# Rescheduled PSUM bank assignment and engine order in a raw-Bass multi-head attention kernel, with constant-fed warm-up and a merged normalise step

A Trainium2 kernel in raw Bass, reviewed for correctness before it was run.

## The reference

~~~python
import numpy as np
import jax
import jax.numpy as jnp
def _softmax(x, axis=-1):
    return jax.nn.softmax(x, axis=axis)
def _gelu(x):
    return jax.nn.gelu(x, approximate=True)
def _silu(x):
    return jax.nn.silu(x)
def _sigmoid(x):
    return jax.nn.sigmoid(x)
def _layernorm(x, axis=-1, eps=1e-05):
    m = jnp.mean(x, axis=axis, keepdims=True)
    v = jnp.var(x, axis=axis, keepdims=True)
    return (x - m) / jnp.sqrt(v + eps)
def _scatter_add(tgt, idx, src, axis=0):
    return tgt.at[idx].add(src)
def _segment_sum(src, seg, n):
    return jax.ops.segment_sum(src, seg, n)
kernel_name = 'mk_conv_seq_d1_conv_nchw512_r4_7d25ea'
def setup_inputs(seed: int=0):
    np.random.seed(seed)
    _w = jnp.asarray
    def _rec_inputs():
        import jax
        import jax.numpy as jnp
        _gk = jax.random.key(seed)
        x = -0.0002928 + 1 * jax.random.normal(jax.random.fold_in(_gk, 1), (2, 128, 16, 16), jnp.float32)
        return x
    x = _rec_inputs()
    def _L0_conv_setup():
        import jax, jax.numpy as jnp
        import numpy as np
        C = 128
        NUM_HEADS = 8
        def _attention(x, Wq, bq, Wk, bk, Wv, bv, gamma):
            B, Cc, H, W = x.shape
            h = NUM_HEADS
            d = Cc // h
            N = H * W
            xf = x.reshape(B, Cc, N)
            q = jnp.einsum('oc,bcn->bon', Wq, xf) + bq[None, :, None]
            k = jnp.einsum('oc,bcn->bon', Wk, xf) + bk[None, :, None]
            v = jnp.einsum('oc,bcn->bon', Wv, xf) + bv[None, :, None]
            q = q.reshape(B, h, d, N)
            k = k.reshape(B, h, d, N)
            v = v.reshape(B, h, d, N)
            energy = jnp.einsum('bhdi,bhdj->bhij', q, k)
            attn = jax.nn.softmax(energy, axis=-1)
            out = jnp.einsum('bhij,bhdj->bhdi', attn, v)
            out = out.reshape(B, Cc, H, W)
            return gamma[0] * out + x
        key = jax.random.key(seed)
        ks = jax.random.split(key, 7)
        B, H, W = (2, 16, 16)
        s = 1.0 / np.sqrt(C)
        x = jax.random.normal(ks[0], (B, C, H, W), dtype=jnp.float32)
        Wq = jax.random.normal(ks[1], (C, C), dtype=jnp.float32) * s
        bq = jnp.zeros((C,), dtype=jnp.float32)
        Wk = jax.random.normal(ks[2], (C, C), dtype=jnp.float32) * s
        bk = jnp.zeros((C,), dtype=jnp.float32)
        Wv = jax.random.normal(ks[3], (C, C), dtype=jnp.float32) * s
        bv = jnp.zeros((C,), dtype=jnp.float32)
        gamma = jnp.array([0.5], dtype=jnp.float32)
        return {'x': x, 'Wq': Wq, 'bq': bq, 'Wk': Wk, 'bk': bk, 'Wv': Wv, 'bv': bv, 'gamma': gamma}
    _L0_conv_all = _L0_conv_setup()
    _L0_conv_in = {k: v for k, v in _L0_conv_all.items() if k in ('Wq', 'bq', 'Wk', 'bk', 'Wv', 'bv', 'gamma')}
    del _L0_conv_all
    return {'x': x, 'L0_conv_Wq': _L0_conv_in['Wq'], 'L0_conv_bq': _L0_conv_in['bq'], 'L0_conv_Wk': _L0_conv_in['Wk'], 'L0_conv_bk': _L0_conv_in['bk'], 'L0_conv_Wv': _L0_conv_in['Wv'], 'L0_conv_bv': _L0_conv_in['bv'], 'L0_conv_gamma': _L0_conv_in['gamma']}
def reference(x, L0_conv_Wq, L0_conv_bq, L0_conv_Wk, L0_conv_bk, L0_conv_Wv, L0_conv_bv, L0_conv_gamma):
    import jax
    import jax.numpy as jnp
    def _L0_conv_ref(x, Wq, bq, Wk, bk, Wv, bv, gamma):
        import jax, jax.numpy as jnp
        import numpy as np
        C = 128
        NUM_HEADS = 8
        def _attention(x, Wq, bq, Wk, bk, Wv, bv, gamma):
            B, Cc, H, W = x.shape
            h = NUM_HEADS
            d = Cc // h
            N = H * W
            xf = x.reshape(B, Cc, N)
            q = jnp.einsum('oc,bcn->bon', Wq, xf) + bq[None, :, None]
            k = jnp.einsum('oc,bcn->bon', Wk, xf) + bk[None, :, None]
            v = jnp.einsum('oc,bcn->bon', Wv, xf) + bv[None, :, None]
            q = q.reshape(B, h, d, N)
            k = k.reshape(B, h, d, N)
            v = v.reshape(B, h, d, N)
            energy = jnp.einsum('bhdi,bhdj->bhij', q, k)
            attn = jax.nn.softmax(energy, axis=-1)
            out = jnp.einsum('bhij,bhdj->bhdi', attn, v)
            out = out.reshape(B, Cc, H, W)
            return gamma[0] * out + x
        return _attention(x, Wq, bq, Wk, bk, Wv, bv, gamma)
    def _gn(v, G=32, eps=1e-05):
        B_, C_, H_, W_ = v.shape
        g = v.reshape(B_, G, C_ // G, H_, W_)
        m = jnp.mean(g, axis=(2, 3, 4), keepdims=True)
        s = jnp.var(g, axis=(2, 3, 4), keepdims=True)
        return ((g - m) / jnp.sqrt(s + eps)).reshape(v.shape)
    def _ln_c(v, eps=1e-06):
        m = jnp.mean(v, axis=1, keepdims=True)
        s = jnp.var(v, axis=1, keepdims=True)
        return (v - m) / jnp.sqrt(s + eps)
    def _ln_t(v, eps=1e-05):
        m = jnp.mean(v, axis=-1, keepdims=True)
        s = jnp.var(v, axis=-1, keepdims=True)
        return (v - m) / jnp.sqrt(s + eps)
    def _to_tokens(v):
        B_, C_, H_, W_ = v.shape
        return v.reshape(B_, C_, H_ * W_).transpose(0, 2, 1)
    def _from_tokens(t, like):
        B_, C_, H_, W_ = like.shape
        return t.transpose(0, 2, 1).reshape(B_, C_, H_, W_)
    x = _L0_conv_ref(x, L0_conv_Wq, L0_conv_bq, L0_conv_Wk, L0_conv_bk, L0_conv_Wv, L0_conv_bv, L0_conv_gamma)
    return x
_drawn_inputs = setup_inputs
def setup_inputs(seed=0):
    import zlib
    import numpy as np
    out = dict(_drawn_inputs(seed))
    spreads = {'L0_conv_bq': (0.0, 0.1), 'L0_conv_bk': (0.0, 0.1), 'L0_conv_bv': (0.0, 0.1)}
    factors = {}
    for name, (base, spread) in spreads.items():
        noise = np.random.default_rng([zlib.crc32(name.encode()), seed]).standard_normal(out[name].shape)
        drawn = base * np.exp(spread * noise) if base else spread * noise
        out[name] = jnp.asarray(drawn.astype(out[name].dtype))
    for name, factor in factors.items():
        out[name] = (out[name] * factor).astype(out[name].dtype)
    return out
~~~

## The kernel before

This version passed the check below.

~~~python
import concourse.bass as bass
from concourse import mybir
from contextlib import ExitStack
B, C, HW = 2, 128, 256
HEADS, D = 8, 16
Q = 32
HPC = 128 // Q
AHEAD = 6
GROUPS = HEADS // HPC
CHUNKS = B * GROUPS
NH = HPC * CHUNKS
T = HW // 128
SLOTS = 3
WARM = 6
BQ, BK, BK_LO, BK_H1, IS_LO, IS_HI, BV, GAMMA, HEAD = 0, 2, 4, 6, 8, 9, 10, 11, 12
PARAMS = 16
def build(nc, first, second, third, out):
    f32, f32r, bf16 = mybir.dt.float32, mybir.dt.float32r, mybir.dt.bfloat16
    ACT, ALU, AX = mybir.ActivationFunctionType, mybir.AluOpType, mybir.AxisListType
    IDENT = ACT.Identity
    with ExitStack() as ctx:
        def sb(name, shape, dt=f32):
            return ctx.enter_context(nc.sbuf_tensor(name, shape, dt))
        def ps(name, shape):
            return ctx.enter_context(nc.psum_tensor(name, shape, f32))
        def sem(name):
            return ctx.enter_context(nc.semaphore(name))
        first_sb = sb("first_sb", [128, 256 + HW + PARAMS])
        second_sb = sb("second_sb", [128, 256 + HW])
        third_sb = sb("third_sb", [128, 256])
        x_sb = [t[:, 256:256 + HW] for t in (first_sb, second_sb)]
        wqk_sb = [t[:, 0:256].rearrange("p (n o) -> p n o", n=2) for t in (first_sb, second_sb)]
        par_sb = first_sb[:, 256 + HW:256 + HW + PARAMS]
        wv_sb, id_sb = third_sb[:, 0:128], third_sb[:, 128:256]
        id_r = sb("id_r", [128, 128], f32r)
        junk = sb("junk", [128, Q], bf16)
        warm = sb("warm", [128, 1])
        q_hh = sb("q_hh", [128, CHUNKS, HW], f32r)
        q_lo = sb("q_lo", [128, CHUNKS, HW], f32r)
        q_ls = sb("q_ls", [128, CHUNKS, HW], f32r)
        k_tmp = sb("k_tmp", [128, CHUNKS, HW], f32r)
        k_hl = sb("k_hl", [128, CHUNKS, HW], f32r)
        k_h1 = sb("k_h1", [128, CHUNKS, HW], f32r)
        k_of = sb("k_of", [128, NH, HW], f32r)
        v_sb = sb("v_sb", [128, B * T, HEADS, 2 * D])
        rowmax = sb("rowmax", [128, CHUNKS, HPC, T])
        shift = sb("shift", [128, CHUNKS, T, HPC, Q], f32r)
        p_sb = sb("p_sb", [128, 2, HPC, T, HW])
        o_sb = sb("o_sb", [128, CHUNKS, HW])
        rden = sb("rden", [128, CHUNKS, T, HPC])
        o_t = sb("o_t", [128, B, T, HEADS, D])
        gbv = sb("gbv", [128, 1])
        xg = sb("xg", [C, B, HW])
        y_sb = sb("y_sb", [C, B, HW])
        banks = [ps(f"bank{n}", [128, 512]) for n in range(8)]
        s_ps = banks[0:SLOTS]
        e_ps = banks[SLOTS:2 * SLOTS]
        m_ps, o_ps = banks[6], banks[7]
        y_ps = [banks[b][:, 0:HW] for b in range(B)]
        q_ps = [banks[n][:, 0:HW] for n in (3, 5, 7, 4)]
        k_ps = [banks[n][:, 0:HW] for n in (4, 6, 3, 5)]
        v_ps = banks[7]
        in_first, in_second, in_third = (sem(n) for n in ("in_first", "in_second", "in_third"))
        junk_set, ones_set, shift_zeroed, id_rounded = (
            sem(n) for n in ("junk_set", "ones_set", "shift_zeroed", "id_rounded"))
        q_projected, k_projected, v_projected = (sem(n) for n in ("q_projected", "k_projected", "v_projected"))
        q_hh_ready, q_lo_ready, q_ls_ready = (sem(n) for n in ("q_hh_ready", "q_lo_ready", "q_ls_ready"))
        k_tmp_ready, k_hl_ready, k_h1_ready = (sem(n) for n in ("k_tmp_ready", "k_hl_ready", "k_h1_ready"))
        k_of_ready, v_ready, gbv_ready, xg_ready = (sem(n) for n in ("k_of_ready", "v_ready", "gbv_ready", "xg_ready"))
        scored, maxed, shift_ready, shift_placed = (
            sem(n) for n in ("scored", "maxed", "shift_ready", "shift_placed"))
        head_scored, head_exped, chunk_summed, sums_copied = (
            sem(n) for n in ("head_scored", "head_exped", "chunk_summed", "sums_copied"))
        sums_turned, rden_ready, o_t_ready, image_turned, y_ready = (
            sem(n) for n in ("sums_turned", "rden_ready", "o_t_ready", "image_turned", "y_ready"))
        stored = [sem(f"stored{b}") for b in range(B)]
        def rows(g):
            return slice(Q * g, Q * g + Q)
        out_d = out.rearrange("b c h w -> b c (h w)")
        block = ctx.enter_context(nc.Block())
        @block.sync
        def _(sp):
            sp.dma_start(first_sb[:], first).then_inc(in_first, 16)
            sp.dma_start(second_sb[:], second).then_inc(in_second, 16)
            sp.dma_start(third_sb[:], third).then_inc(in_third, 16)
            for b in range(B):
                sp.wait_ge(y_ready, b + 1)
                sp.dma_start(out_d[b], y_sb[:, b]).then_inc(stored[b], 16)
            for b in range(B):
                sp.wait_ge(stored[b], 16)
        @block.gpsimd
        def _(pool):
            nc.gpsimd.memset(shift[:].bitcast(f32), 0.0).then_inc(shift_zeroed, 1)
            nc.gpsimd.memset(v_sb[:, :, :, D:2 * D], 1.0).then_inc(ones_set, 1)
            pool.wait_ge(in_first, 16)
            nc.gpsimd.tensor_tensor(gbv[:], par_sb[:, BV:BV + 1], par_sb[:, GAMMA:GAMMA + 1],
                                    ALU.mult).then_inc(gbv_ready, 1)
            pool.wait_ge(in_third, 16)
            nc.gpsimd.tensor_copy(id_r[:], id_sb[:]).then_inc(id_rounded, 1)
            pool.wait_ge(shift_zeroed, 1)
            def isolate(c):
                pool.wait_ge(k_hl_ready, c + 1)
                for g in range(HPC):
                    nc.gpsimd.tensor_scalar(k_of[:, HPC * c + g], k_hl[:, c].bitcast(f32),
                                            par_sb[:, HEAD + g:HEAD + g + 1], 1.0, ALU.mult,
                                            ALU.mult).then_inc(k_of_ready, 1)
            def negate(c):
                pool.wait_ge(maxed, HPC * (c + 1))
                nc.gpsimd.tensor_scalar(shift[:, c, :, :, D:D + 1],
                                        rowmax[:, c].rearrange("p g (t o) -> p t g o", o=1), -1.0, 1.0,
                                        ALU.mult, ALU.mult).then_inc(shift_ready, 1)
            def residual(b):
                pool.wait_ge((in_first, in_second)[b], 16)
                nc.gpsimd.tensor_scalar(xg[:, b], x_sb[b], 1.0, gbv[:], ALU.mult, ALU.add).then_inc(xg_ready, 1)
            isolate(0)
            negate(0)
            pool.wait_ge(gbv_ready, 1)
            isolate(1)
            negate(1)
            isolate(2)
            residual(0)
            negate(2)
            isolate(3)
            residual(1)
            negate(3)
        @block.scalar
        def _(act):
            act.wait_ge(junk_set, 1)
            nc.scalar.activation(warm[:], junk[:, 0:1], ACT.Exp)
            act.wait_ge(in_first, 16)
            def col(n):
                return par_sb[:, n:n + 1]
            def round_queries(c):
                act.wait_ge(q_projected, c + 1)
                nc.scalar.activation(q_hh[:, c], q_ps[c], IDENT, bias=col(BQ + c % GROUPS)).then_inc(q_hh_ready, 1)
            def round_keys(c):
                act.wait_ge(k_projected, c + 1)
                nc.scalar.activation(k_tmp[:, c], k_ps[c], IDENT, bias=col(BK_LO + c % GROUPS),
                                     scale=col(IS_LO)).then_inc(k_tmp_ready, 1)
            def keys_and_ones(c):
                act.wait_ge(k_hl_ready, c + 1)
                nc.scalar.activation(k_h1[:, c], k_ps[c], IDENT, bias=col(BK_H1 + c % GROUPS),
                                     scale=col(IS_HI)).then_inc(k_h1_ready, 1)
            def exp(n):
                c, g = n // HPC, n % HPC
                act.wait_ge(head_scored, n + 1)
                if c >= 2:
                    act.wait_ge(chunk_summed, c - 1)
                nc.scalar.activation(p_sb[:, c % 2, g].rearrange("p t n -> p (t n)"), e_ps[n % SLOTS][:],
                                     ACT.Exp).then_inc(head_exped, 1)
            def copy_sums(c):
                act.wait_ge(chunk_summed, c + 1)
                nc.scalar.activation(o_sb[:, c], o_ps[:, 0:HW], ACT.Copy).then_inc(sums_copied, 1)
            for c in range(CHUNKS):
                round_keys(c)
                round_queries(c)
                keys_and_ones(c)
            act.wait_ge(v_projected, 1)
            act.wait_ge(ones_set, 1)
            nc.scalar.activation(v_sb[:, :, :, 0:D].rearrange("p t h d -> p (t h) d"),
                                 v_ps[:].rearrange("p (n d) -> p n d", d=D), ACT.Copy).then_inc(v_ready, 1)
            for n in range(NH):
                exp(n)
                if n > HPC and n % HPC == 2:
                    copy_sums(n // HPC - 1)
            copy_sums(CHUNKS - 1)
        @block.vector
        def _(dve):
            nc.vector.memset(junk[:], 0.5).then_inc(junk_set, 1)
            dve.wait_ge(in_first, 16)
            def col(n):
                return par_sb[:, n:n + 1]
            def split_keys(c):
                dve.wait_ge(k_tmp_ready, c + 1)
                nc.vector.scalar_tensor_tensor(out=k_hl[:, c], in0=k_ps[c], scalar=col(BK + c % GROUPS),
                                               in1=k_tmp[:, c].bitcast(f32), op0=ALU.add,
                                               op1=ALU.subtract).then_inc(k_hl_ready, 1)
            def split_queries(c):
                dve.wait_ge(q_hh_ready, c + 1)
                nc.vector.scalar_tensor_tensor(out=q_lo[:, c], in0=q_ps[c], scalar=col(BQ + c % GROUPS),
                                               in1=q_hh[:, c].bitcast(f32), op0=ALU.add,
                                               op1=ALU.subtract).then_inc(q_lo_ready, 1)
            def maximum(n):
                dve.wait_ge(scored, n + 1)
                nc.vector.tensor_reduce(rowmax[:, n // HPC, n % HPC], s_ps[n % SLOTS][:].rearrange("p (t n) -> p t n", t=T),
                                        axis=AX.X, op=ALU.max).then_inc(maxed, 1)
            def place(c):
                dve.wait_ge(shift_placed, c + 1)
                dve.wait_ge(q_lo_ready, c + 1)
                nc.vector.scalar_tensor_tensor(out=q_ls[:, c], in0=q_lo[:, c].bitcast(f32), scalar=col(IS_HI),
                                               in1=m_ps[:, 0:HW], op0=ALU.mult,
                                               op1=ALU.add).then_inc(q_ls_ready, 1)
            def normalise(c):
                b, g = c // GROUPS, c % GROUPS
                sums = m_ps[:, HW:2 * HW].rearrange("p (t g d) -> p t g d", t=T, d=Q)
                dve.wait_ge(sums_turned, c + 1)
                nc.vector.reciprocal(rden[:, c], sums[:, :, :, D]).then_inc(rden_ready, 1)
                dve.wait_ge(rden_ready, c + 1)
                for t in range(T):
                    last = nc.vector.tensor_tensor(o_t[:, b, t, HPC * g:HPC * g + HPC], sums[:, t, :, 0:D],
                                            rden[:, c, t].rearrange("p (g o) -> p g o", o=1).to_broadcast([128, HPC, D]), ALU.mult)
                last.then_inc(o_t_ready, 1)
            def residual(b):
                dve.wait_ge(image_turned, b + 1)
                dve.wait_ge(xg_ready, b + 1)
                nc.vector.scalar_tensor_tensor(out=y_sb[:, b], in0=y_ps[b], scalar=col(GAMMA),
                                               in1=xg[:, b], op0=ALU.mult, op1=ALU.add).then_inc(y_ready, 1)
            split_keys(0)
            split_queries(0)
            maximum(0)
            split_keys(1)
            maximum(1)
            maximum(2)
            split_queries(1)
            maximum(3)
            split_keys(2)
            place(0)
            split_keys(3)
            split_queries(2)
            split_queries(3)
            for n in range(HPC, NH):
                maximum(n)
                if n % HPC == 0 and n > HPC:
                    place(n // HPC - 1)
                if n == NH - 2:
                    normalise(0)
            place(CHUNKS - 1)
            normalise(1)
            residual(0)
            normalise(2)
            normalise(3)
            residual(1)
        @block.tensor
        def _(pe):
            def mm(o, lhsT, rhs, start=True, stop=True):
                return nc.tensor.matmul(o, lhsT, rhs, start=start, stop=stop)
            def project_keys(c):
                if c == 2:
                    pe.wait_ge(q_lo_ready, 1)
                if c == 3:
                    pe.wait_ge(q_lo_ready, 2)
                mm(k_ps[c], wqk_sb[c % GROUPS][:, 1], x_sb[c // GROUPS]).then_inc(k_projected, 1)
            def project_queries(c):
                if c == 3:
                    pe.wait_ge(k_h1_ready, 1)
                mm(q_ps[c], wqk_sb[c % GROUPS][:, 0], x_sb[c // GROUPS]).then_inc(q_projected, 1)
            def score(n):
                c, g = n // HPC, n % HPC
                if n >= SLOTS:
                    pe.wait_ge(maxed, n + 1 - SLOTS)
                if g == 0:
                    pe.wait_ge(q_hh_ready, c + 1)
                    pe.wait_ge(k_hl_ready, c + 1)
                for t in range(T):
                    last = mm(s_ps[n % SLOTS][:, HW * t:HW * t + HW], q_hh[rows(g), c, 128 * t:128 * t + 128],
                              k_hl[rows(g), c])
                last.then_inc(scored, 1)
            def turn_shift(c):
                pe.wait_ge(shift_ready, c + 1)
                if c == 0:
                    pe.wait_ge(k_h1_ready, 2)
                    pe.wait_ge(id_rounded, 1)
                if c >= 3:
                    pe.wait_ge(o_t_ready, c - 2)
                for t in range(T):
                    last = mm(m_ps[:, 128 * t:128 * t + 128], shift[:, c, t].rearrange("p g r -> p (g r)"),
                              id_r[:])
                last.then_inc(shift_placed, 1)
            def score_shifted(n):
                c, g = n // HPC, n % HPC
                if g == 0:
                    pe.wait_ge(q_ls_ready, c + 1)
                    pe.wait_ge(k_h1_ready, c + 1)
                if n == 0:
                    pe.wait_ge(k_h1_ready, 3)
                if n == 1:
                    pe.wait_ge(q_lo_ready, 4)
                if n == 2:
                    pe.wait_ge(k_h1_ready, 4)
                if n >= SLOTS:
                    pe.wait_ge(head_exped, n + 1 - SLOTS)
                pe.wait_ge(k_of_ready, n + 1)
                for t in range(T):
                    o = e_ps[n % SLOTS][:, HW * t:HW * t + HW]
                    keys = slice(128 * t, 128 * t + 128)
                    mm(o, k_of[:, n, keys], q_hh[:, c], stop=False)
                    last = mm(o, k_h1[rows(g), c, keys], q_ls[rows(g), c], start=False)
                last.then_inc(head_scored, 1)
            def weigh(c):
                b, group = c // GROUPS, c % GROUPS
                pe.wait_ge(head_exped, HPC * c + HPC)
                pe.wait_ge(v_ready, 1)
                if c:
                    pe.wait_ge(sums_copied, c)
                for t in range(T):
                    for g in range(HPC):
                        last = mm(o_ps[rows(g), 0:HW], v_sb[:, T * b + t, HPC * group + g],
                                  p_sb[:, c % 2, g, t], start=(t == 0), stop=(t == T - 1))
                last.then_inc(chunk_summed, 1)
            def turn_sums(c):
                pe.wait_ge(sums_copied, c + 1)
                if c:
                    pe.wait_ge(o_t_ready, c)
                pe.wait_ge(q_ls_ready, min(c + 3, CHUNKS))
                for t in range(T):
                    last = nc.tensor.transpose(m_ps[:, HW + 128 * t:HW + 128 * t + 128],
                                               o_sb[:, c, 128 * t:128 * t + 128], id_sb)
                last.then_inc(sums_turned, 1)
            def turn_image(b):
                pe.wait_ge(o_t_ready, GROUPS * (b + 1))
                pe.wait_ge(maxed, NH)
                for t in range(T):
                    last = nc.tensor.transpose(y_ps[b][:, 128 * t:128 * t + 128],
                                               o_t[:, b, t].rearrange("p h d -> p (h d)"), id_sb)
                last.then_inc(image_turned, 1)
            pe.wait_ge(junk_set, 1)
            for n in range(WARM):
                mm(banks[0][0:Q, :], junk[:], junk[:, 0:1].to_broadcast([128, 512]))
            pe.wait_ge(in_first, 16)
            project_keys(0)
            project_queries(0)
            pe.wait_ge(in_second, 16)
            project_keys(1)
            score(0)
            score(1)
            project_queries(1)
            score(2)
            project_keys(2)
            score(3)
            project_queries(2)
            score(4)
            project_keys(3)
            project_queries(3)
            score(5)
            turn_shift(0)
            pe.wait_ge(in_third, 16)
            pe.wait_ge(q_lo_ready, 3)
            for n in range(B * T):
                last = mm(v_ps[:, 128 * n:128 * n + 128], x_sb[n // T][:, 128 * (n % T):128 * (n % T) + 128],
                          wv_sb)
            last.then_inc(v_projected, 1)
            for n in range(NH):
                c, g = n // HPC, n % HPC
                if g == HPC - 1 and c + 1 < CHUNKS:
                    turn_shift(c + 1)
                score_shifted(n)
                if n + AHEAD < NH:
                    score(n + AHEAD)
                if c and g == 1:
                    weigh(c - 1)
                if c >= 2 and g == 0:
                    turn_sums(c - 2)
                if n == NH - 2:
                    turn_image(0)
            turn_sums(CHUNKS - 2)
            weigh(CHUNKS - 1)
            turn_sums(CHUNKS - 1)
            turn_image(B - 1)
def kernel(x, L0_conv_Wq, L0_conv_bq, L0_conv_Wk, L0_conv_bk, L0_conv_Wv, L0_conv_bv, L0_conv_gamma):
    import numpy as np
    import concourse.bacc as bacc
    from concourse.bass_utils import run_bass_kernel_spmd
    def twice(a):
        a = np.asarray(a)
        a = a.reshape(a.shape[:-1] + (GROUPS, HPC, 1, D))
        return np.ascontiguousarray(np.broadcast_to(a, a.shape[:-2] + (2, D))).reshape(a.shape[:-4] + (GROUPS, 128))
    upper = (np.arange(128) % Q) < D
    par = np.zeros((128, PARAMS), np.float32)
    for g in range(GROUPS):
        par[:, BQ + g] = twice(L0_conv_bq)[g]
        par[:, BK + g] = twice(L0_conv_bk)[g]
        par[~upper, BK_LO + g] = twice(L0_conv_bk)[g][~upper]
        par[upper, BK_H1 + g] = twice(L0_conv_bk)[g][upper]
        par[~upper, BK_H1 + g] = 1.0
    par[~upper, IS_LO] = 1.0
    par[upper, IS_HI] = 1.0
    par[:, BV] = np.asarray(L0_conv_bv)
    par[:, GAMMA] = np.asarray(L0_conv_gamma)[0]
    par[np.arange(128), HEAD + np.arange(128) // Q] = 1.0
    wq_t, wk_t = twice(np.asarray(L0_conv_Wq).T), twice(np.asarray(L0_conv_Wk).T)
    x = np.asarray(x)
    image = [x[b].reshape(C, HW) for b in range(B)]
    arrays = {
        "first_dram": np.concatenate([wq_t[:, 0], wk_t[:, 0], image[0], par], axis=1),
        "second_dram": np.concatenate([wq_t[:, 1], wk_t[:, 1], image[1]], axis=1),
        "third_dram": np.concatenate([np.asarray(L0_conv_Wv).T, np.eye(128, dtype=np.float32)], axis=1),
    }
    nc = bacc.Bacc("TRN2", target_bir_lowering=False, num_devices=1)
    f32 = mybir.dt.float32
    args = [nc.dram_tensor(n, a.shape, f32, kind="ExternalInput").ap() for n, a in arrays.items()]
    out = nc.dram_tensor("out_dram", (B, C, 16, 16), f32, kind="ExternalOutput").ap()
    build(nc, *args, out)
    return run_bass_kernel_spmd(nc, [arrays], core_ids=[0]).results[0]["out_dram"]
~~~

## The change

The change reorders the attention pipeline so that the first shifted scores start sooner. The last chunk's projections move into the head loop, and the V projection moves to the bank that later holds shifts and turned sums. Warm-up operands come from built-in constants instead of a memset tile, one more warm-up matmul is issued, and each chunk's normalisation becomes one multiply over both token halves. Waits are re-derived for the new bank sharing.

~~~diff
--- before.py
+++ after.py
@@ -10,9 +10,9 @@
 CHUNKS = B * GROUPS
 NH = HPC * CHUNKS
 T = HW // 128
 SLOTS = 3
-WARM = 6
+WARM = 7
 BQ, BK, BK_LO, BK_H1, IS_LO, IS_HI, BV, GAMMA, HEAD = 0, 2, 4, 6, 8, 9, 10, 11, 12
 PARAMS = 16
 def build(nc, first, second, third, out):
     f32, f32r, bf16 = mybir.dt.float32, mybir.dt.float32r, mybir.dt.bfloat16
@@ -32,9 +32,8 @@
         wqk_sb = [t[:, 0:256].rearrange("p (n o) -> p n o", n=2) for t in (first_sb, second_sb)]
         par_sb = first_sb[:, 256 + HW:256 + HW + PARAMS]
         wv_sb, id_sb = third_sb[:, 0:128], third_sb[:, 128:256]
         id_r = sb("id_r", [128, 128], f32r)
-        junk = sb("junk", [128, Q], bf16)
         warm = sb("warm", [128, 1])
         q_hh = sb("q_hh", [128, CHUNKS, HW], f32r)
         q_lo = sb("q_lo", [128, CHUNKS, HW], f32r)
         q_ls = sb("q_ls", [128, CHUNKS, HW], f32r)
@@ -53,17 +52,17 @@
         xg = sb("xg", [C, B, HW])
         y_sb = sb("y_sb", [C, B, HW])
         banks = [ps(f"bank{n}", [128, 512]) for n in range(8)]
         s_ps = banks[0:SLOTS]
-        e_ps = banks[SLOTS:2 * SLOTS]
+        e_ps = [banks[5], banks[3], banks[4]]
         m_ps, o_ps = banks[6], banks[7]
         y_ps = [banks[b][:, 0:HW] for b in range(B)]
-        q_ps = [banks[n][:, 0:HW] for n in (3, 5, 7, 4)]
-        k_ps = [banks[n][:, 0:HW] for n in (4, 6, 3, 5)]
-        v_ps = banks[7]
+        q_ps = [banks[3][:, 0:HW], banks[5][:, 0:HW], banks[4][:, 0:HW], banks[7][:, HW:2 * HW]]
+        k_ps = [banks[4][:, 0:HW], banks[7][:, 0:HW], banks[3][:, 0:HW], banks[7][:, 0:HW]]
+        v_ps = banks[6]
         in_first, in_second, in_third = (sem(n) for n in ("in_first", "in_second", "in_third"))
-        junk_set, ones_set, shift_zeroed, id_rounded = (
-            sem(n) for n in ("junk_set", "ones_set", "shift_zeroed", "id_rounded"))
+        ones_set, shift_zeroed, id_rounded = (
+            sem(n) for n in ("ones_set", "shift_zeroed", "id_rounded"))
         q_projected, k_projected, v_projected = (sem(n) for n in ("q_projected", "k_projected", "v_projected"))
         q_hh_ready, q_lo_ready, q_ls_ready = (sem(n) for n in ("q_hh_ready", "q_lo_ready", "q_ls_ready"))
         k_tmp_ready, k_hl_ready, k_h1_ready = (sem(n) for n in ("k_tmp_ready", "k_hl_ready", "k_h1_ready"))
         k_of_ready, v_ready, gbv_ready, xg_ready = (sem(n) for n in ("k_of_ready", "v_ready", "gbv_ready", "xg_ready"))
@@ -113,21 +112,20 @@
                 pool.wait_ge((in_first, in_second)[b], 16)
                 nc.gpsimd.tensor_scalar(xg[:, b], x_sb[b], 1.0, gbv[:], ALU.mult, ALU.add).then_inc(xg_ready, 1)
             isolate(0)
             negate(0)
+            isolate(1)
+            isolate(2)
+            negate(1)
+            isolate(3)
             pool.wait_ge(gbv_ready, 1)
-            isolate(1)
-            negate(1)
-            isolate(2)
             residual(0)
             negate(2)
-            isolate(3)
             residual(1)
             negate(3)
         @block.scalar
         def _(act):
-            act.wait_ge(junk_set, 1)
-            nc.scalar.activation(warm[:], junk[:, 0:1], ACT.Exp)
+            nc.scalar.activation(warm[:], nc.const_aps.tensor(1.0, [128, 1], f32), ACT.Exp)
             act.wait_ge(in_first, 16)
             def col(n):
                 return par_sb[:, n:n + 1]
             def round_queries(c):
@@ -137,9 +135,12 @@
                 act.wait_ge(k_projected, c + 1)
                 nc.scalar.activation(k_tmp[:, c], k_ps[c], IDENT, bias=col(BK_LO + c % GROUPS),
                                      scale=col(IS_LO)).then_inc(k_tmp_ready, 1)
             def keys_and_ones(c):
-                act.wait_ge(k_hl_ready, c + 1)
+                if c == 0:
+                    act.wait_ge(k_hl_ready, 1)
+                else:
+                    act.wait_ge(k_projected, c + 1)
                 nc.scalar.activation(k_h1[:, c], k_ps[c], IDENT, bias=col(BK_H1 + c % GROUPS),
                                      scale=col(IS_HI)).then_inc(k_h1_ready, 1)
             def exp(n):
                 c, g = n // HPC, n % HPC
@@ -150,24 +151,31 @@
                                      ACT.Exp).then_inc(head_exped, 1)
             def copy_sums(c):
                 act.wait_ge(chunk_summed, c + 1)
                 nc.scalar.activation(o_sb[:, c], o_ps[:, 0:HW], ACT.Copy).then_inc(sums_copied, 1)
-            for c in range(CHUNKS):
-                round_keys(c)
+            round_keys(0)
+            round_queries(0)
+            keys_and_ones(0)
+            for c in range(1, CHUNKS - 1):
                 round_queries(c)
                 keys_and_ones(c)
+                round_keys(c)
             act.wait_ge(v_projected, 1)
             act.wait_ge(ones_set, 1)
             nc.scalar.activation(v_sb[:, :, :, 0:D].rearrange("p t h d -> p (t h) d"),
                                  v_ps[:].rearrange("p (n d) -> p n d", d=D), ACT.Copy).then_inc(v_ready, 1)
             for n in range(NH):
                 exp(n)
+                if n == 3:
+                    keys_and_ones(3)
+                    round_keys(3)
+                if n == 4:
+                    round_queries(3)
                 if n > HPC and n % HPC == 2:
                     copy_sums(n // HPC - 1)
             copy_sums(CHUNKS - 1)
         @block.vector
         def _(dve):
-            nc.vector.memset(junk[:], 0.5).then_inc(junk_set, 1)
             dve.wait_ge(in_first, 16)
             def col(n):
                 return par_sb[:, n:n + 1]
             def split_keys(c):
@@ -195,36 +203,41 @@
                 sums = m_ps[:, HW:2 * HW].rearrange("p (t g d) -> p t g d", t=T, d=Q)
                 dve.wait_ge(sums_turned, c + 1)
                 nc.vector.reciprocal(rden[:, c], sums[:, :, :, D]).then_inc(rden_ready, 1)
                 dve.wait_ge(rden_ready, c + 1)
-                for t in range(T):
-                    last = nc.vector.tensor_tensor(o_t[:, b, t, HPC * g:HPC * g + HPC], sums[:, t, :, 0:D],
-                                            rden[:, c, t].rearrange("p (g o) -> p g o", o=1).to_broadcast([128, HPC, D]), ALU.mult)
+                last = nc.vector.tensor_tensor(
+                    o_t[:, b, :, HPC * g:HPC * g + HPC], sums[:, :, :, 0:D],
+                    rden[:, c].rearrange("p t (g o) -> p t g o", o=1).to_broadcast([128, T, HPC, D]), ALU.mult)
                 last.then_inc(o_t_ready, 1)
             def residual(b):
                 dve.wait_ge(image_turned, b + 1)
                 dve.wait_ge(xg_ready, b + 1)
                 nc.vector.scalar_tensor_tensor(out=y_sb[:, b], in0=y_ps[b], scalar=col(GAMMA),
                                                in1=xg[:, b], op0=ALU.mult, op1=ALU.add).then_inc(y_ready, 1)
             split_keys(0)
             split_queries(0)
-            maximum(0)
+            for n in range(HPC):
+                maximum(n)
             split_keys(1)
-            maximum(1)
-            maximum(2)
             split_queries(1)
-            maximum(3)
+            place(0)
             split_keys(2)
-            place(0)
+            split_queries(2)
+            for n in range(HPC, 2 * HPC):
+                maximum(n)
+            place(1)
             split_keys(3)
-            split_queries(2)
+            maximum(8)
+            maximum(9)
             split_queries(3)
-            for n in range(HPC, NH):
-                maximum(n)
-                if n % HPC == 0 and n > HPC:
-                    place(n // HPC - 1)
-                if n == NH - 2:
-                    normalise(0)
+            maximum(10)
+            maximum(11)
+            maximum(12)
+            place(2)
+            maximum(13)
+            maximum(14)
+            normalise(0)
+            maximum(15)
             place(CHUNKS - 1)
             normalise(1)
             residual(0)
             normalise(2)
@@ -237,13 +250,16 @@
             def project_keys(c):
                 if c == 2:
                     pe.wait_ge(q_lo_ready, 1)
                 if c == 3:
-                    pe.wait_ge(q_lo_ready, 2)
+                    pe.wait_ge(k_hl_ready, 2)
+                    pe.wait_ge(k_h1_ready, 2)
                 mm(k_ps[c], wqk_sb[c % GROUPS][:, 1], x_sb[c // GROUPS]).then_inc(k_projected, 1)
             def project_queries(c):
+                if c == 2:
+                    pe.wait_ge(k_h1_ready, 1)
                 if c == 3:
-                    pe.wait_ge(k_h1_ready, 1)
+                    pe.wait_ge(k_hl_ready, 4)
                 mm(q_ps[c], wqk_sb[c % GROUPS][:, 0], x_sb[c // GROUPS]).then_inc(q_projected, 1)
             def score(n):
                 c, g = n // HPC, n % HPC
                 if n >= SLOTS:
@@ -257,9 +273,9 @@
                 last.then_inc(scored, 1)
             def turn_shift(c):
                 pe.wait_ge(shift_ready, c + 1)
                 if c == 0:
-                    pe.wait_ge(k_h1_ready, 2)
+                    pe.wait_ge(v_ready, 1)
                     pe.wait_ge(id_rounded, 1)
                 if c >= 3:
                     pe.wait_ge(o_t_ready, c - 2)
                 for t in range(T):
@@ -271,13 +287,13 @@
                 if g == 0:
                     pe.wait_ge(q_ls_ready, c + 1)
                     pe.wait_ge(k_h1_ready, c + 1)
                 if n == 0:
-                    pe.wait_ge(k_h1_ready, 3)
+                    pe.wait_ge(q_lo_ready, 2)
                 if n == 1:
-                    pe.wait_ge(q_lo_ready, 4)
+                    pe.wait_ge(k_hl_ready, 3)
                 if n == 2:
-                    pe.wait_ge(k_h1_ready, 4)
+                    pe.wait_ge(q_lo_ready, 3)
                 if n >= SLOTS:
                     pe.wait_ge(head_exped, n + 1 - SLOTS)
                 pe.wait_ge(k_of_ready, n + 1)
                 for t in range(T):
@@ -289,9 +305,11 @@
             def weigh(c):
                 b, group = c // GROUPS, c % GROUPS
                 pe.wait_ge(head_exped, HPC * c + HPC)
                 pe.wait_ge(v_ready, 1)
-                if c:
+                if c == 0:
+                    pe.wait_ge(q_lo_ready, 4)
+                else:
                     pe.wait_ge(sums_copied, c)
                 for t in range(T):
                     for g in range(HPC):
                         last = mm(o_ps[rows(g), 0:HW], v_sb[:, T * b + t, HPC * group + g],
@@ -312,43 +330,45 @@
                 for t in range(T):
                     last = nc.tensor.transpose(y_ps[b][:, 128 * t:128 * t + 128],
                                                o_t[:, b, t].rearrange("p h d -> p (h d)"), id_sb)
                 last.then_inc(image_turned, 1)
-            pe.wait_ge(junk_set, 1)
             for n in range(WARM):
-                mm(banks[0][0:Q, :], junk[:], junk[:, 0:1].to_broadcast([128, 512]))
+                mm(banks[0][0:Q, :], nc.const_aps.tensor(1.0, [128, Q], bf16), nc.const_aps.tensor(1.0, [128, 512], bf16))
             pe.wait_ge(in_first, 16)
             project_keys(0)
             project_queries(0)
             pe.wait_ge(in_second, 16)
             project_keys(1)
+            project_queries(1)
             score(0)
             score(1)
-            project_queries(1)
             score(2)
-            project_keys(2)
-            score(3)
-            project_queries(2)
-            score(4)
-            project_keys(3)
-            project_queries(3)
-            score(5)
-            turn_shift(0)
             pe.wait_ge(in_third, 16)
-            pe.wait_ge(q_lo_ready, 3)
             for n in range(B * T):
                 last = mm(v_ps[:, 128 * n:128 * n + 128], x_sb[n // T][:, 128 * (n % T):128 * (n % T) + 128],
                           wv_sb)
             last.then_inc(v_projected, 1)
+            score(3)
+            project_keys(2)
+            project_queries(2)
+            turn_shift(0)
+            score(4)
+            score(5)
+            ahead = {1: [6], 2: [7], 3: [8], 4: [9, 10]}
             for n in range(NH):
                 c, g = n // HPC, n % HPC
-                if g == HPC - 1 and c + 1 < CHUNKS:
+                if n in (7, 11):
                     turn_shift(c + 1)
                 score_shifted(n)
-                if n + AHEAD < NH:
-                    score(n + AHEAD)
-                if c and g == 1:
-                    weigh(c - 1)
+                for m in ahead.get(n, [n + 6] if 4 < n < NH - 6 else []):
+                    score(m)
+                if n == 3:
+                    turn_shift(1)
+                    project_keys(3)
+                if n == 4:
+                    project_queries(3)
+                if n in (6, 9, 13):
+                    weigh(n // HPC - 1)
                 if c >= 2 and g == 0:
                     turn_sums(c - 2)
                 if n == NH - 2:
                     turn_image(0)
~~~

## The check

The check is the build for the chip, then a run in the instruction-level simulator with its race detector on. The run must end, and the outputs must be finite and agree with the reference within bounds. The ways it can end:

A. it passes
B. a data race: two accesses to the same memory (SBUF, PSUM or DRAM) that nothing orders, a PSUM bank conflict among them
C. a semaphore race: a wait that different increments can meet, or an increment or clear that is not ordered with a wait and can change what the wait sees
D. deadlock or hang: instructions wait on each other for ever, whether the build finds the cycle, the simulator stops, or the run times out
E. NaN or inf turns up in an output or on the way
F. wrong values: finite, but they differ from the reference by more than the check allows
G. a read of memory that was never written or still holds another tile's data, or an access out of bounds
H. the build refuses the kernel: no space, an operand or instruction that the hardware rules do not allow, or a check of the builder such as low-precision accumulation
I. the chip stops the program with an error

## The review, before the run

**PSUM bank reuse (riskiest)**

- **Bank 3** holds `q_ps[0]`, then `k_ps[2]`, then `e_ps[1]`.
  - `project_keys(2)` waits `q_lo_ready >= 1`. That DVE read follows ACT's read through `q_hh_ready`.
  - `score_shifted(1)` waits `k_hl_ready >= 3`. ACT now runs `keys_and_ones(2)` and then `round_keys(2)`, and DVE follows on `k_tmp_ready`. The `k_h1` read is therefore covered only by ACT's in-order completion. The Trainium skill's PSUM page says ScalarE queues are strict FIFO. The old code already leaned on in-order completion, for example through `last.then_inc(o_t_ready, 1)` on DVE.
- **Bank 4** holds `k_ps[0]`, `q_ps[2]`, `e_ps[2]`. The guards are `k_h1_ready >= 1` (ACT itself waits `k_hl_ready` for c=0) and `q_lo_ready >= 3`. Safe.
- **Bank 5** holds `q_ps[1]`, then `e_ps[0]`. The guard is `q_lo_ready >= 2` at n=0. Safe.
- **Bank 7** holds `k_ps[1]`, `k_ps[3]` (low half), `q_ps[3]` (high half), then `o_ps`.
  - `project_keys(3)` waits `k_hl_ready` and `k_h1_ready >= 2`.
  - `project_queries(3)` waits `k_hl_ready >= 4`, so PE does not write the high half while ACT or DVE reads the low half.
  - `weigh(0)` waits `q_lo_ready >= 4`. Later `weigh` calls wait `sums_copied`.
- **Bank 6** holds `v_ps`, then shifts (low) and sums (high).
  - `turn_shift(0)` waits `v_ready`. Shifts 1 to 3 follow `q_ls_ready` waits from the preceding g==0 head.
  - `turn_shift(3)` also waits `o_t_ready >= 1`. `turn_sums(0)` and `turn_sums(1)` wait `q_ls_ready` 3 and 4.
- **Banks 0 and 1** as `y_ps` are guarded by `maxed >= 16`.

**ACT against DVE reads of one bank**

Dropping the `k_hl_ready` wait in `keys_and_ones` for c≥1 is matched by moving it ahead of `round_keys`. Both ACT reads precede DVE's read, so no concurrent read remains.

**Deadlock**

- The scores issued are 0–5 in the prologue, 6, 7, 8, 9 and 10 at n=1–4, and 11–15 at n=5–9. Each appears once and in order.
- `turn_shift(0)` needs `maxed` 4, met by `score(3)`, and `v_ready`. ACT reaches `v_ready` after chunk 2's projections, which PE issues earlier.
- `turn_shift(1)` at n=3 needs `maxed` 8. `score(7)` was issued at n=2.
- `project_queries(3)` at n=4 needs `split_keys(3)`. That follows `place(1)`, whose shift was placed at n=3, and `round_keys(3)`, which follows `exp(3)`.
- `score(12)` at n=6 needs `q_hh_ready` 4. ACT supplies it after `exp(4)`.
- `turn_shift(2)` at n=7 needs `maxed` 12, and `score(11)` ran at n=5.
- `turn_shift(3)` at n=11 needs `maxed` 16. `normalise(0)` sits before `maximum(15)` and needs `turn_sums(0)`, issued at n=8.
- `copy_sums(0)`, `copy_sums(1)` and `copy_sums(2)` follow exp 6, 10 and 14. The matching `weigh` calls are at n=6, 9 and 13. `turn_image(0)` at n=14 needs `normalise(1)`, fed by `turn_sums(1)` at n=12.
- Pool's order is consistent with DVE: `isolate(2)` before `negate(1)`, and `isolate(3)` before `negate(2)`.

**Semaphores**

Each counter has one incrementing engine, and chunks run 0, 1, 2, 3 on every counter.

**SBUF reuse**

- `p_sb` reuse waits `chunk_summed >= c - 1`.
- `residual` still follows `gbv_ready`.
- `rden` keeps its same-engine wait, and `place` keeps `q_lo_ready`.

**Shapes**

- The merged multiply has output, `sums` and broadcast `rden` all at [128, 2, 4, 16].
- That is three free dimensions. The Trainium skill's DVE operand page describes the tensor-tensor layout as three 3-D patterns. Only one input is in PSUM.

**Constants**

- The warm-up needs 1.0 to exist as a constant in both fp32 and bf16. It also uses a zero-step stationary operand.
- The old moving operand was already a zero-step broadcast.
- The result lands in bank 0 and is overwritten by `score(0)` on the same engine with `start=True`.
- Constant initialisation must precede the block. The code shown does not display this.

**Numerics**

The arithmetic per element is unchanged. Every accumulation group still opens with `start=True`, and no open group shares a bank and quadrant with another start.

**Least trusted place**

The `const_aps` operands, followed by the bank 3 handover that depends on ACT order.

A 86%, B 5%, C 1%, D 2%, E 0.5%, F 1%, G 1%, H 3%, I 0.5%.

Forecast: A

## The result

The version passed the check.

## Which parts matter

Each of these was run through the same check:

- the change without its part at lines 199 to 245 (from `for t in range(T):`) of the kernel before: failed with a data race ("PsumBankConflict: PSUM bank conflict (core 0): PE WRITE(bank4) and the earlier Activation READ(bank4) both use PSUM bank 4, partitions 0-31, and nothing orders them: the earlier instruction is Activation instruction #4 and engine PE is only synchronized with Activation instructions through #3. Two engines may not access one 2048-byte PSUM bank within the same 32-partition quadrant at the same time, reads included and whether or not their bytes overlap (here partitions 0-127 on Activation and 0-127 on PE): the bank is one single-ported RAM per partition a")
- the change without its part at lines 261 to 293 (from `pe.wait_ge(k_h1_ready, 2)`) of the kernel before: failed with a data race ("PsumBankConflict: PSUM bank conflict (core 0): PE WRITE(bank6) and the earlier Activation READ(bank6) both use PSUM bank 6, partitions 0-31, and nothing orders them: the earlier instruction is Activation instruction #11 and engine PE is only synchronized with Activation instructions through #6. Two engines may not access one 2048-byte PSUM bank within the same 32-partition quadrant at the same time, reads included and whether or not their bytes overlap (here partitions 0-127 on Activation and 0-127 on PE): the bank is one single-ported RAM per partition ")

## Why

The version holds because every new tenant of a PSUM bank waits for the last reader of the old one, and because no in-order engine waits for something queued behind it. Two runs with parts left out fix two of the handovers. In both, counting the warm `Exp` as Activation instruction #1 makes the printed numbers fit.

**Bank 4.** `k_ps[0]` is followed by `q_ps[2]`. The last ACT reader of `k_ps[0]` is `keys_and_ones(0)`, ACT #4, after `round_keys(0)` (#2) and `round_queries(0)` (#3). PE's waits up to this point, such as `q_lo_ready` 1 and `q_hh_ready` 1, reach only #3. The new `pe.wait_ge(k_h1_ready, 1)` under `if c == 2:` in `project_queries` reaches #4. The run without lines 199 to 245 restores the old waits and stops on bank 4 with exactly #4 against "through #3".

**Bank 6.** `v_ps` is followed by the shifts. ACT's chunk 1 is #5 to #7, chunk 2 is #8 to #10, and the V copy is #11. `turn_shift(0)` now has `pe.wait_ge(v_ready, 1)`. The old `k_h1_ready` 2 reaches only #6, and the run without lines 261 to 293 stops on bank 6 with #11 against "through #6".

**Banks 3, 4 and 5 as `e_ps`.** `v_ready` precedes `score_shifted(0)` in PE order, so ACT reads up to #11 are already covered. What remains is DVE.
- At n=0, `q_lo_ready` 2 adds little, since `place(0)` follows `split_queries(1)` on DVE and `q_ls_ready` 1 is waited for.
- At n=1, `k_hl_ready` 3 covers `split_keys(2)`.
- At n=2, `q_lo_ready` 3 covers `split_queries(2)`. Both of these come after `place(0)`, so dropping either wait would leave a DVE read against a PE write (not run).

**Bank 7.** The halves have different owners but form one bank. `project_queries(3)` waits `k_hl_ready` 4, which follows both ACT reads and the DVE read of `k_ps[3]`. `weigh(0)` waits `q_lo_ready` 4; PE's earlier `maxed` 10, for `score(12)`, stops short of `split_queries(3)` on DVE. Omitting either wait on its own was not run.

**The ACT order.** `keys_and_ones(c)` for c≥1 waits only `k_projected` and stands before `round_keys(c)`.
- Keeping the old `k_hl_ready` wait in this order would stop ACT on itself (not run). `split_keys(1)` needs `k_tmp_ready` 2, which `round_keys(1)` gives later on ACT.
- Keeping both the old order and the old wait would close a longer cycle (not run). On DVE, `place(0)` stands before `split_keys(2)` and waits for `turn_shift(0)`. That waits for `v_ready`, which on ACT stands behind `keys_and_ones(2)`.

As written, ACT's chunk 2 waits only on projections, and their guards (`q_lo_ready` 1, `k_h1_ready` 1) come before `place(0)`.

**Constants and the merged multiply.** The full run shows that the build accepts the three `const_aps` operands, and that the one `tensor_tensor` over [128, T, HPC, D] gives values within bounds.

**Not settled.** Each left-out part holds several edits, and a run stops at its first fault. In the second run, the restored `q_lo_ready` 4 at n=1 would also stand ahead of `project_queries(3)` at n=4, a cycle that the race hid. The bank 3, 5 and 7 guards were not tried one at a time.

## On a chip

The pass says nothing about speed: the Trainium skill's TensorE page says the array's clock is released by a free-running window of activity time, not by a count of matmuls, so the code alone does not show what `WARM = 7` gains. No chip run is shown, so the bank handovers rest on the simulator's model of PSUM conflicts and of in-order completion on ACT and DVE.

## The review in hindsight

The forecast of A was right. The bank-by-bank ledger decided it. The lines giving `k_h1_ready >= 1` for bank 4 and "`turn_shift(0)` waits `v_ready`" for bank 6 name the very waits whose absence the two runs reported.

The deadlock part has one real gap. It says "ACT reaches `v_ready` after chunk 2's projections, which PE issues earlier", and does not place `place(0)` ahead of `split_keys(2)` on DVE. With that order, ACT's chunk 2 must wait on nothing from `split_keys(2)`. Dropping the `k_hl_ready` wait is therefore needed for progress, while the review weighs it only as a matter of concurrent reads.

Naming the `const_aps` operands as least trusted was fair, since the printed code does not show how they are initialised. The runs put the weight on the bank 4 and bank 6 waits.

## What to carry to other kernels

When a change moves tensors between PSUM banks, list each bank's tenants in order and, for each handover, the last reading instruction on ACT and on DVE separately. Then check that the writer's wait reaches that instruction: in both failing runs PE had waits that reached into ACT's order, but they stopped short of the last reader. Treat two halves of one bank as one resource, as the tool message says reads count and bytes need not overlap.
